# A change to a kernel

A Trainium2 kernel in raw Bass. Each change is traced through the code before it is run; then its result is given, and at the end why.

## The inputs

The reference program's inputs, by name, type and shape:

~~~text
x: float32 [64, 128, 128]
adj: float32 [64, 128, 128]
L0_gnn_W: float32 [128, 128]
L0_gnn_a: float32 [256]
L1_gnn_W: float32 [128, 128]
L1_gnn_a: float32 [256]
L2_gnn_W_l: float32 [128, 128]
L2_gnn_W_r: float32 [128, 128]
L2_gnn_w_attn: float32 [16]
L3_gnn_widths: float32 [20]
L3_gnn_offsets: float32 [20]
L3_gnn_w_in2f: float32 [128, 128]
L3_gnn_fw1: float32 [20, 128]
L3_gnn_fb1: float32 [128]
L3_gnn_fw2: float32 [128, 128]
L3_gnn_fb2: float32 [128]
L3_gnn_ow1: float32 [128, 128]
L3_gnn_ob1: float32 [128]
L3_gnn_ow2: float32 [128, 128]
L3_gnn_ob2: float32 [128]
~~~

## The kernel

This version passes the check below. Parts that the changes do not touch are left out, as marked.

~~~python
import math
from contextlib import ExitStack
import concourse.bass as bass
from concourse import mybir
FP32 = mybir.dt.float32
BF16 = mybir.dt.bfloat16
I32 = mybir.dt.int32
ALU = mybir.AluOpType
ACT = mybir.ActivationFunctionType
X = mybir.AxisListType.X
B = 64
N = 128
F = 128
H = 8
FH = F // H
R = 20
SLOPE = 0.2
EPS = 1e-5
LOG2 = math.log(2.0)
CUTOFF = 5.0
CUT0 = 1.0
CUT1 = 0.5 * (math.cos(math.pi / CUTOFF) + 1.0)
QUAD = 4
QUADS = B // QUAD
MASKED = 1.0e30
ROUNDER = 1.5 * 2.0 ** 23
RING = 4
STEPS = 8
LAST_STAGE = 4
X3_KEPT = 16 + 16 * B // 2
HE = FH + 1
TILES = 16
DVE_TILES = [9] * STEPS
ACT_TILES = [2, 1, 2, 1, 2, 1, 2, 1]
class Item:
    def __init__(self, turn, offset, body=RING, total=B):
        self.turn, self.offset, self.body, self.total = turn, offset, body, total
        self.static = isinstance(turn, int)
        self.slot4, self.slot2 = offset % 4, offset % 2
    def there(self):
        return not self.static or 0 <= self.body * self.turn + self.offset < self.total
    def count(self, per_item=1, plus=0):
        return (self.body * per_item) * self.turn + (per_item * self.offset + plus)
    def loads(self, slots=RING):
        return (16 * self.body // slots) * self.turn + 16 * (self.offset // slots + 1)
    def columns(self, width=F):
        start = (self.body * width) * self.turn + width * self.offset
        return slice(start, start + width) if self.static else bass.ds(start, width)
    def pick(self, array):
        if self.static:
            return array[self.body * self.turn + self.offset]
        return array[bass.ds(self.body * self.turn + self.offset, 1)].rearrange("a n f -> (a n) f")
class Chain:
    def __init__(self, semaphore, names, turns):
        self.semaphore, self.names, self.turns = semaphore, names.split(), turns
    def after(self, name, outer, turn=0):
        stages = len(self.names)
        index = 0 if name == "start" else self.names.index(name) + 1
        return (stages * self.turns + 1) * outer + stages * turn + (index + 1)
GRAPH_STAGES = """
    turned0 turned0_kept projected0 h0 scores0 edges0 masked0 max0 probs0 probsT0 probsT0_kept attended0 recip0 weight0
# ... lines 62 to 70 left out
PAIR_STAGES = "added lrelu summed kept"
ROW_STAGES = """
    offset squares exponents rest radial hidden bias abs exp ln softplus ssp filter
    size cosine raised cut weighed messages kept"""
def wait(engine, semaphore, value, most=None):
    if isinstance(value, int):
        if value <= 0:
            return
        if most is not None:
            value = min(value, most)
    engine.wait_ge(semaphore, value)
def build(nc, x, adj, W0, a0, W1, a1, W_l, W_r, w_attn, widths, offsets, w_in2f, fw1, fb1, fw2, fb2,
          ow1, ob1, ow2, ob2, ident_in, heads_in, out):
    ctx = ExitStack()
    with ctx:
        def sb(name, shape, dt=FP32):
            return ctx.enter_context(nc.sbuf_tensor(name, shape, dt))
        def sem(name):
            return ctx.enter_context(nc.semaphore(name))
# ... lines 90 to 114 left out
        filt = sb("filt", [F, 12])
        halves = sb("halves", [N, QUAD])
        epses = sb("epses", [N, QUAD])
        brow = sb("brow", [1, 2, F])
        rowb = sb("rowb", [N, F])
# ... lines 120 to 147 left out
        Z = sb("Z", [F, 2, 4, TILES, N])
# ... lines 149 to 166 left out
        bank = [ctx.enter_context(nc.psum_tensor(f"bank{i}", [128, 512], FP32)) for i in range(8)]
        X0, X1, X2, T = bank[0], bank[1], bank[2], bank[3]
        GL = bank[4:6]
        E = bank[6:8]
# ... lines 171 to 242 left out
        s_e2 = sem("prob2_done")
        s_pT = sem("prob2_transposed")
        s_pC = sem("pT_copied")
        s_at2 = sem("attended2")
        s_rs2 = sem("recip2")
        s_nm2 = sem("att2_done")
        s_act2 = sem("act2_done")
        s_sm2 = sem("sum2_done")
        s_st2 = sem("stats2")
        s_ag2 = sem("var2")
        s_ve2 = sem("var2_eps")
        s_rd2 = sem("rstd2")
        s_x3 = sem("x3_done")
        s_x3k = [sem(f"x3_kept{i}") for i in range(2)]
        s_x3T = sem("x3_adj_transposed")
        s_x3C = sem("x3_adj_copied")
        s_y3 = sem("y3_projected")
        s_y3C = sem("y3_copied")
        s_ag3 = sem("aggregated3")
        s_ys = sem("ysum_done")
        s_agC = sem("agg_kept")
        s_cst = sem("minus_half_set")
        s_bz = sem("out_hidden")
        s_bzb = sem("out_hidden_bias")
        s_ba = sem("out_abs")
        s_be = sem("out_exp")
        s_bl = sem("out_log")
        s_bmx = sem("out_ssp")
        s_bo = sem("out_projected")
        s_xr = sem("out_row_added")
        s_br = sem("out_residual")
        s_bs = sem("out_stats")
        s_bv = sem("out_var")
        s_bve = sem("out_var_eps")
        s_brd = sem("out_rstd")
        s_bnb = sem("out_shift")
        s_by = sem("out_normed")
        s_store = [sem(f"stored{i}") for i in range(4)]
        space = Z[:, :, :, :, :].rearrange("p a b c j -> p (a b c j)")
        def last(k):
            return space[:, k * 4 * QUAD * N:(k + 1) * 4 * QUAD * N].rearrange("p (a n) -> p a n", a=4)
        absz, expz, lnz, ssp, res, fin = (last(k) for k in range(6))
        mom = sb("mom", [N, 4, QUAD, 16])
        block = ctx.enter_context(nc.Block())
        def bcast(ap, shape):
            return ap.to_broadcast(shape)
        hidden = [X0, X1, GL[0], GL[1]]
        outs = [X2, T, E[0], E[1]]
        def in_last_phase(engine, period):
            for turn in range(2):
                for u in range(4):
                    period(turn, u)
            with engine.Fori(2, QUADS // 4) as turn:
                for u in range(4):
                    period(turn, u)
            for u in range(4):
                period(QUADS // 4, u)
        def fours_of(turn, u):
            return (Item(turn, u - k, 4, QUADS) for k in range(5))
        def last_phase_sync(sp):
            def period(turn, u):
                a, b, c, d, e = fours_of(turn, u)
                if e.there():
                    source = fin[:, e.slot4, :].rearrange("p (g f) -> p g f", g=QUAD)
                    if e.static:
                        first = QUAD * (4 * e.turn + e.offset)
                        to = out[first:first + QUAD]
                    else:
                        to = out[bass.ds(QUAD * 4 * e.turn + QUAD * e.offset, QUAD)]
                    wait(sp, s_by, e.count(plus=1))
                    sp.dma_start(to.rearrange("g n f -> n g f"), source).then_inc(s_store[e.slot4], 16)
            in_last_phase(sp, period)
            for k in range(4):
                sp.wait_ge(s_store[k], 16 * QUADS // 4)
        def last_phase_tensor(pe):
            mm = nc.tensor.matmul
            pe.wait_ge(s_agC, B)
            pe.wait_ge(s_e2, 2 * B)
            def period(turn, u):
                a, b, c, d, e = fours_of(turn, u)
                if a.there():
                    mm(hidden[a.slot4][:, :], ow1s[:, :], agg_all[:, a.columns(QUAD * N)], start=True, stop=True)\
                        .then_inc(s_bz, 1)
                if c.there():
                    wait(pe, s_bmx, c.count(plus=1))
                    for g in range(QUAD):
                        ins = mm(outs[c.slot4][:, g * F:(g + 1) * F], ssp[:, c.slot4, g * N:(g + 1) * N], ow2s[:, :],
                                 start=True, stop=True)
                    ins.then_inc(s_bo, 1)
            in_last_phase(pe, period)
        def last_phase_scalar(act):
            A = nc.scalar.activation
            nc.scalar.preload_act_table_set("natural_log_exp_and_others")
            def period(turn, u):
                a, b, c, d, e = fours_of(turn, u)
                def normed(groups):
                    for g in groups:
                        ins = A(fin[:, e.slot4, g * F:(g + 1) * F], res[:, e.slot4, g * F:(g + 1) * F], ACT.Identity,
                                scale=mom[:, e.slot4, g, 9:10], bias=mom[:, e.slot4, g, 10:11])
                    return ins
                if b.there():
                    wait(act, s_bz, b.count(plus=1))
                    wait(act, s_zu, B * STEPS)
                    A(absz[:, b.slot4, :], hidden[b.slot4][:, :], ACT.Abs, bias=vec[:, 6:7]).then_inc(s_ba, 1)
                if e.there():
                    wait(act, s_bnb, e.count(plus=1))
                    wait(act, s_store[e.slot4], e.loads(4) - 16)
                    normed((0,))
                if b.there():
                    wait(act, s_ba, b.count(plus=1))
                    A(expz[:, b.slot4, :], absz[:, b.slot4, :], ACT.Exp, scale=-1.0).then_inc(s_be, 1)
                if e.there():
                    normed((1,))
                if b.there():
                    wait(act, s_be, b.count(plus=1))
                    A(lnz[:, b.slot4, :], expz[:, b.slot4, :], ACT.Ln, bias=1.0).then_inc(s_bl, 1)
                if e.there():
                    normed((2, 3)).then_inc(s_by, 1)
            in_last_phase(act, period)
        def last_phase_vector(dve):
            V = nc.vector
            dve.wait_ge(s_x3k[0], X3_KEPT)
            dve.wait_ge(s_x3k[1], X3_KEPT)
            def period(turn, u):
                a, b, c, d, e = fours_of(turn, u)
                if e.there():
                    wait(dve, s_brd, e.count(plus=1))
                    V.scalar_tensor_tensor(mom[:, e.slot4, :, 10], mom[:, e.slot4, :, 6], -1.0,
                                           mom[:, e.slot4, :, 9], ALU.mult, ALU.mult).then_inc(s_bnb, 1)
                if d.there():
                    wait(dve, s_bo, d.count(plus=1))
                    wait(dve, s_xr, d.count(plus=1))
                    V.tensor_tensor(res[:, d.slot4, :], outs[d.slot4][:, :], x3_all[:, d.columns(QUAD * F)],
                                    ALU.add).then_inc(s_br, 1)
                    wait(dve, s_br, d.count(plus=1))
                    for g in range(QUAD):
                        ins = V.bn_stats(mom[:, d.slot4, g, 0:6], res[:, d.slot4, g * F:(g + 1) * F])
                    ins.then_inc(s_bs, 1)
                    wait(dve, s_bs, d.count(plus=1))
                if c.there():
                    wait(dve, s_bl, c.count(plus=1))
                    V.scalar_tensor_tensor(ssp[:, c.slot4, :], hidden[c.slot4][:, :], vec[:, 8:9], lnz[:, c.slot4, :],
                                           ALU.max, ALU.add).then_inc(s_bmx, 1)
                if d.there():
                    for g in range(QUAD):
                        ins = V.bn_aggr(mom[:, d.slot4, g, 6:8], mom[:, d.slot4, g, 0:6])
                    ins.then_inc(s_bv, 1)
            in_last_phase(dve, period)
        def last_phase_pool(pool):
            G = nc.gpsimd
            pool.wait_ge(s_x3k[0], X3_KEPT)
            pool.wait_ge(s_x3k[1], X3_KEPT)
            def period(turn, u):
                a, b, c, d, e = fours_of(turn, u)
                if b.there():
                    kept = x3_all[:, b.columns(QUAD * F)].rearrange("p (g f) -> p g f", g=QUAD)
                    G.tensor_tensor(kept, kept, bcast(rowb[:, :].rearrange("p (k f) -> p k f", k=1), [N, QUAD, F]),
                                    ALU.add).then_inc(s_xr, 1)
                if d.there():
                    wait(pool, s_bv, d.count(plus=1))
                    G.tensor_tensor(mom[:, d.slot4, :, 8], mom[:, d.slot4, :, 7], epses[:, :], ALU.add)\
                        .then_inc(s_bve, 1)
                    wait(pool, s_bve, d.count(plus=1))
                    G.tensor_tensor(mom[:, d.slot4, :, 9], mom[:, d.slot4, :, 8], halves[:, :], ALU.pow)\
                        .then_inc(s_brd, 1)
            in_last_phase(pool, period)
        s_verdict = sem("verdict_parts")
        s_vsum = sem("verdict_summed")
        s_flag = sem("flag_ready")
        s_gx = sem("general_x_loaded")
        s_ga = sem("general_adj_loaded")
        s_gd = sem("general_rows_loaded")
        s_gout = sem("general_out_stored")
        graph = Chain(sem("general_graph_stages"), GRAPH_STAGES, 1)
        pairs = Chain(sem("general_pair_stages"), PAIR_STAGES, N // 4)
        rows3 = Chain(sem("general_row_stages"), ROW_STAGES, N // 4)
        used = [0]
        def room(cols):
            used[0] += cols
            assert used[0] <= 2 * 4 * TILES * N
            return space[:, used[0] - cols:used[0]]
        g_x = [room(F) for _ in range(5)]
        g_adj, g_adjT, g_xT, g_dst0 = (room(N) for _ in range(4))
        g_h = room(F + 1)
        g_score, g_edge, g_masked, g_prob, g_probT = (room(N) for _ in range(5))
        g_norm, g_mix, g_act, g_sum = (room(F) for _ in range(4))
        g_small = room(64)
        g_gl, g_gr, g_grn = (room(N) for _ in range(3))
        g_pair, g_pairL = room(4 * N), room(4 * N)
        g_e, g_e2 = room(H * N), room(H * N)
        g_none = room(N)
        g_sgn = room(H)
        g_d, g_dif, g_rad, g_z, g_y, g_w = (room(4 * N) for _ in range(6))
        g_turn, g_whole, g_cut = (room(4 * N) for _ in range(3))
        g_yT, g_agg = room(N), room(N)
        g_bias = room(1)
        def four(ap):
            return ap.rearrange("p (q j) -> p q j", j=N)
        def general_sync(sp):
            every_row = adj.rearrange("g i j -> (g i) j")
            with sp.Fori(0, B) as g:
                sp.dma_start(g_x[0], x[bass.ds(g, 1)].rearrange("a n f -> (a n) f")).then_inc(s_gx, 16)
                sp.dma_start(g_adj, adj[bass.ds(g, 1)].rearrange("a n f -> (a n) f")).then_inc(s_ga, 16)
                with sp.Fori(0, N // 4) as i:
                    four_rows = every_row[bass.ds(N * g + 4 * i, 4)].rearrange("(a q) j -> a q j", a=1)
                    sp.wait_ge(rows3.semaphore, rows3.after("start", g, i))
                    sp.dma_start(four(g_d), four_rows.to_broadcast([N, 4, N])).then_inc(s_gd, 16)
                sp.wait_ge(graph.semaphore, graph.after("layer3", g))
                sp.dma_start(out[bass.ds(g, 1)].rearrange("a n f -> (a n) f"), g_x[4]).then_inc(s_gout, 16)
                sp.wait_ge(s_gout, 16 * g + 16)
                sp.sem_inc(graph.semaphore, 1)
        def general_tensor(pe):
            mm = nc.tensor.matmul
            turn = nc.tensor.transpose
            done = graph.semaphore
            with pe.Fori(0, B) as g:
# ... lines 459 to 482 left out
                with pe.Fori(0, N // 4) as i:
                    pe.wait_ge(pairs.semaphore, pairs.after("lrelu", g, i))
                    for k in range(4):
                        ins = mm(X1[:, k * H:(k + 1) * H], g_pairL[:, k * N:(k + 1) * N], g_sgn,
                                 start=True, stop=True)
                    ins.then_inc(pairs.semaphore, 1)
                pe.wait_ge(done, graph.after("pairs", g))
                for h in range(H):
                    ins = turn((X0, X1)[h // 4][:, h % 4 * N:(h % 4 + 1) * N],
                               g_e.rearrange("p (i h) -> p i h", h=H)[:, :, h], ident[:, :])
                ins.then_inc(done, 1)
                pe.wait_ge(done, graph.after("sums2", g))
                for h in range(H):
                    ins = turn((X0, X1)[h // 4][:, h % 4 * N:(h % 4 + 1) * N], g_e2[:, h * N:(h + 1) * N],
                               ident[:, :])
                ins.then_inc(done, 1)
                pe.wait_ge(done, graph.after("probsT2_kept", g))
                for h in range(H):
                    ins = mm(X2[:, h * FH:(h + 1) * FH], g_e[:, h * N:(h + 1) * N], g_grn[:, h * FH:(h + 1) * FH],
                             start=True, stop=True)
                ins.then_inc(done, 1)
                pe.wait_ge(done, graph.after("layer2", g))
                turn(X0[:, 0:N], g_x[3], ident[:, :]).then_inc(done, 1)
# ... lines 506 to 517 left out
        def general_scalar(act):
            A = nc.scalar.activation
            done = graph.semaphore
            with act.Fori(0, B) as g:
                for layer in range(2):
# ... lines 523 to 525 left out
                    act.wait_ge(done, graph.after(f"h{layer}", g))
                    A(g_score, X0[:, 2 * F:2 * F + N], (ACT.Tanh, ACT.Identity)[layer], bias=g_h[:, F:F + 1])\
                        .then_inc(done, 1)
                    act.wait_ge(done, graph.after(f"max{layer}", g))
                    A(g_prob, g_masked, ACT.Exp, bias=g_small[:, 0:1], accum_out=g_small[:, 1:2]).then_inc(done, 1)
                    act.wait_ge(done, graph.after(f"probsT{layer}", g))
                    A(g_probT, X2[:, 0:N], ACT.Copy).then_inc(done, 1)
# ... lines 533 to 538 left out
                with act.Fori(0, N // 4) as i:
                    act.wait_ge(pairs.semaphore, pairs.after("summed", g, i))
                    A(g_e[:, bass.ds(4 * H * i, 4 * H)], X1[:, 0:4 * H], ACT.Copy).then_inc(pairs.semaphore, 1)
                act.wait_ge(done, graph.after("shifted2", g))
                A(g_e, g_e2, ACT.Exp).then_inc(done, 1)
# ... lines 544 to 550 left out
                with act.Fori(0, N // 4) as i:
                    act.wait_ge(rows3.semaphore, rows3.after("rest", g, i))
                    A(g_rad[0:R, :], g_dif[0:R, :], ACT.Exp).then_inc(rows3.semaphore, 1)
                    act.wait_ge(rows3.semaphore, rows3.after("bias", g, i))
                    A(g_y, g_z, ACT.Abs).then_inc(rows3.semaphore, 1)
                    act.wait_ge(rows3.semaphore, rows3.after("abs", g, i))
                    A(g_y, g_y, ACT.Exp, scale=-1.0).then_inc(rows3.semaphore, 1)
                    act.wait_ge(rows3.semaphore, rows3.after("exp", g, i))
                    A(g_y, g_y, ACT.Ln, bias=1.0).then_inc(rows3.semaphore, 1)
                    act.wait_ge(rows3.semaphore, rows3.after("filter", g, i))
                    A(g_turn, g_turn, ACT.Abs).then_inc(rows3.semaphore, 1)
                    act.wait_ge(rows3.semaphore, rows3.after("size", g, i))
                    A(g_turn, g_turn, ACT.Sin, scale=-2.0 * math.pi, bias=g_bias[:, 0:1]).then_inc(rows3.semaphore, 1)
                act.wait_ge(done, graph.after("bias3", g))
                A(g_mix, g_norm, ACT.Abs).then_inc(done, 1)
                act.wait_ge(done, graph.after("abs3", g))
                A(g_mix, g_mix, ACT.Exp, scale=-1.0).then_inc(done, 1)
                act.wait_ge(done, graph.after("exp3", g))
                A(g_mix, g_mix, ACT.Ln, bias=1.0).then_inc(done, 1)
        def general_pool(pool):
            G = nc.gpsimd
            done = graph.semaphore
            with pool.Fori(0, B) as g:
                for layer in range(4):
                    pool.wait_ge(done, graph.after(f"var{layer}", g))
                    G.tensor_tensor(g_small[:, 10:11], g_small[:, 9:10], epses[:, 0:1], ALU.add).then_inc(done, 1)
                    pool.wait_ge(done, graph.after(f"vareps{layer}", g))
                    G.tensor_tensor(g_small[:, 11:12], g_small[:, 10:11], halves[:, 0:1], ALU.pow).then_inc(done, 1)
        def general_vector(dve):
            V = nc.vector
            done = graph.semaphore
            def normalize(g, layer):
                dve.wait_ge(done, graph.after(f"added{layer}", g))
                V.bn_stats(g_small[:, 2:8], g_sum).then_inc(done, 1)
                dve.wait_ge(done, graph.after(f"moments{layer}", g))
                dve.sem_inc(done, 1)
                V.bn_aggr(g_small[:, 8:10], g_small[:, 2:8]).then_inc(done, 1)
                dve.wait_ge(done, graph.after(f"rstd{layer}", g))
                V.tensor_scalar(g_x[layer + 1], g_sum, g_small[:, 8:9], g_small[:, 11:12],
                                ALU.subtract, ALU.mult).then_inc(done, 1)
# ... lines 591 to 595 left out
            with dve.Fori(0, B) as g:
# ... lines 597 to 637 left out
                dve.wait_ge(done, graph.after("projected2_kept", g))
                dve.sem_inc(pairs.semaphore, 1)
                with dve.Fori(0, N // 4) as i:
                    dve.wait_ge(pairs.semaphore, pairs.after("start", g, i))
                    V.tensor_tensor(four(g_pair), bcast(g_gl.rearrange("p (a j) -> p a j", a=1), [F, 4, N]),
                                    bcast(g_gr[:, bass.ds(4 * i, 4)].rearrange("p (a k) -> p a k", k=1), [F, 4, N]),
                                    ALU.add).then_inc(pairs.semaphore, 1)
                    dve.wait_ge(pairs.semaphore, pairs.after("added", g, i))
                    V.scalar_tensor_tensor(g_pairL, g_pair, SLOPE, g_pair, ALU.mult, ALU.max)\
                        .then_inc(pairs.semaphore, 1)
                dve.wait_ge(pairs.semaphore, pairs.after("kept", g, N // 4 - 1))
                dve.sem_inc(done, 1)
                dve.wait_ge(done, graph.after("turned_scores2", g))
                for k in range(2):
# ... lines 652 to 681 left out
                dve.wait_ge(done, graph.after("projected3_kept", g))
                dve.sem_inc(rows3.semaphore, 1)
                with dve.Fori(0, N // 4) as i:
                    step = rows3.semaphore
# ... lines 686 to 689 left out
                    V.tensor_scalar(g_cut, g_d, CUTOFF, None, ALU.is_lt).then_inc(step, 1)
                    dve.wait_ge(step, rows3.after("offset", g, i))
                    V.tensor_tensor(g_dif[0:R, :], g_dif[0:R, :], g_dif[0:R, :], ALU.mult)
                    V.tensor_scalar(g_whole, g_turn, ROUNDER, None, ALU.add).then_inc(step, 1)
# ... lines 694 to 713 left out
                    dve.wait_ge(step, rows3.after("messages", g, i))
                    V.tensor_reduce(g_agg[:, bass.ds(4 * i, 4)], four(g_y), X, ALU.add).then_inc(step, 1)
                dve.wait_ge(rows3.semaphore, rows3.after("kept", g, N // 4 - 1))
                dve.sem_inc(done, 1)
                dve.wait_ge(done, graph.after("hidden3", g))
                V.tensor_scalar(g_norm, X0[:, 0:N], vec[:, 6:7], None, ALU.add).then_inc(done, 1)
                dve.wait_ge(done, graph.after("ln3", g))
                V.scalar_tensor_tensor(g_act, g_norm, 0.0, g_mix, ALU.max, ALU.add).then_inc(done, 1)
                dve.wait_ge(done, graph.after("output3", g))
                V.tensor_tensor(g_sum, X2[:, 0:F], g_x[3], ALU.add).then_inc(done, 1)
                normalize(g, 3)
        def find_verdict(dve):
            V = nc.vector
            dve.wait_ge(s_ck2, B)
            dve.wait_ge(s_lc, B)
            dve.wait_ge(s_xaC, B)
            V.tensor_reduce(verdict[:, 0:1], chk_all[:, :], X, ALU.max)
            V.tensor_reduce(verdict[:, 1:2], sum_all[:, :], X, ALU.min)
            V.tensor_reduce(verdict[:, 2:3], deg_all[:, :], X, ALU.min).then_inc(s_verdict, 1)
            dve.wait_ge(s_verdict, 1)
            V.tensor_scalar(verdict[:, 3:4], verdict[:, 0:1], 0.0, None, ALU.is_gt)
            V.tensor_scalar(verdict[:, 4:6], verdict[:, 1:3], 0.0, None, ALU.is_le).then_inc(s_verdict, 1)
            dve.wait_ge(s_vsum, 1)
            V.tensor_reduce(verdict[0:1, 6:7], X0[0:1, 0:3], X, ALU.add).then_inc(s_verdict, 1)
            dve.wait_ge(s_verdict, 3)
            V.tensor_copy(flag[:, :], verdict[0:1, 6:7]).then_inc(s_flag, 1)
        def sum_verdict(pe):
            pe.wait_ge(s_verdict, 2)
            nc.tensor.matmul(X0[0:1, 0:3], ones[:, 0:1], verdict[:, 3:6], start=True, stop=True).then_inc(s_vsum, 1)
        def where_needed(engine, general):
            engine.wait_ge(s_flag, 1)
            count = engine.value_load(flag[0:1, 0:1])
            with engine.If(count > 0):
                general(engine)
        LOADS = 0
        weights = [(ident[:, :], ident_in), (heads[:, :], heads_in), (w0x[:, 0:F], W0), (w1x[:, 0:F], W1),
                   (raw[:, 0, :], W_l), (raw[:, 1, :], W_r), (win[:, :], w_in2f), (w1f[:, :], fw1),
                   (w2f[:, :], fw2), (ow1s[:, :], ow1), (ow2s[:, :], ow2),
                   (vec[:, 0:1], a0.rearrange("(f k) -> f k", k=1)[0:F]),
                   (vec[:, 1:2], a0.rearrange("(f k) -> f k", k=1)[F:2 * F]),
                   (vec[:, 2:3], a1.rearrange("(f k) -> f k", k=1)[0:F]),
                   (vec[:, 3:4], a1.rearrange("(f k) -> f k", k=1)[F:2 * F]),
                   (vec[:, 4:5], fb1.rearrange("(f k) -> f k", k=1)),
                   (vec[:, 5:6], fb2.rearrange("(f k) -> f k", k=1)),
                   (vec[:, 6:7], ob1.rearrange("(f k) -> f k", k=1)),
                   (radial[:, 0:1], widths.rearrange("(f k) -> f k", k=1)),
                   (radial[:, 1:2], offsets.rearrange("(f k) -> f k", k=1)),
                   (brow[:, 1, :], ob2.rearrange("(k f) -> k f", k=1))]
        weights += [(vec[FH * h:FH * (h + 1), 7:8], w_attn.rearrange("(f k) -> f k", k=1)) for h in range(H)]
        LOADS = len(weights)
        def load_first(sp, g):
            wait(sp, s_sm0, g.count(plus=-3), B)
            sp.dma_start(xin[:, g.slot4, :], g.pick(x)).then_inc(s_x[g.slot4], 16)
            wait(sp, s_ck, g.count(plus=-3), B)
            wait(sp, s_xaT, g.count(plus=-3), B)
            sp.dma_start(adj_a[:, g.slot4, :], g.pick(adj)).then_inc(s_aa[g.slot4], 16)
        @block.sync
        def _(sp):
            for to, source in weights:
                sp.dma_start(to, source).then_inc(s_w, 16)
            for k in range(2):
                sp.sem_inc(s_x3k[k], 16)
            sp.sem_inc(s_x3T, 1)
            def period(fours, u):
                g = Item(fours, u)
                if g.there():
                    load_first(sp, g)
                g = Item(fours, u - 1)
                if g.there():
                    wait(sp, s_x3T, g.count(plus=-2))
                    sp.dma_start(adj_b[:, g.slot4, :], g.pick(adj)).then_inc(s_ab[g.slot4], 16)
                g = Item(fours, u - 4)
                if g.there():
                    wait(sp, s_x3, g.count(plus=1))
                    sp.dma_start(x3_all[:, g.columns()], x3[:, g.slot2, :]).then_inc(s_x3k[g.slot2], 16)
            for u in range(RING):
                period(0, u)
            with sp.Fori(1, B // RING) as fours:
                for u in range(RING):
                    period(fours, u)
            for u in range(LAST_STAGE):
                period(B // RING, u)
            for k in range(2):
                sp.wait_ge(s_x3k[k], X3_KEPT)
            last_phase_sync(sp)
            where_needed(sp, general_sync)
        @block.tensor
        def _(pe):
            mm = nc.tensor.matmul
            pe.wait_ge(s_w, 16 * LOADS)
            nc.tensor.transpose(X0[:, 0:F], w0x[:, 0:F], ident[:, :])
            nc.tensor.transpose(X0[:, F:2 * F], w1x[:, 0:F], ident[:, :]).then_inc(s_wT, 1)
            pe.wait_ge(s_wTC, 1)
            mm(X1[:, 0:2], raw[:, 2, :], vec[:, 0:2], start=True, stop=True)
            mm(X1[:, 2:4], raw[:, 3, :], vec[:, 2:4], start=True, stop=True).then_inc(s_wa, 1)
            pe.wait_ge(s_scl, 1)
            nc.tensor.transpose(X2[:, 0:F], raw[:, 4, :], ident[:, :])
            nc.tensor.transpose(X2[:, F:2 * F], raw[:, 5, :], ident[:, :])
            nc.tensor.transpose(X2[:, 2 * F:3 * F], raw[:, 1, :], ident[:, :]).then_inc(s_wlr, 1)
            pe.wait_ge(s_rad, 1)
            pe.wait_ge(s_ones, 1)
            mm(T[:, 0:2], w1f[:, :], radial[:, 6:8], start=True, stop=True)
            mm(T[0:1, F:2 * F], ones[:, 0:1], ow2s[:, :], start=True, stop=True).then_inc(s_hid, 1)
            pe.wait_ge(s_row, 1)
            mm(X1[:, 0:F], act1[:, 0, :], ow2s[:, :], start=True, stop=False)
            mm(X1[:, 0:F], ones[0:1, :], brow[0:1, 0, :], start=False, stop=True).then_inc(s_row, 1)
            pe.wait_ge(s_ssp, 1)
            mm(T[:, 2:4], w2f[:, :], filt[:, 6:8], start=True, stop=True).then_inc(s_fil, 1)
            pe.wait_ge(s_ready, 1)
            def pair_sums(g, step):
                half, t = step // 4, step % 4
                wait(pe, s_zv, g.count(STEPS, step + 1))
                wait(pe, s_za, g.count(STEPS, step + 1))
                wait(pe, s_zp, g.count(STEPS, step + 1))
                if t == 0:
                    wait(pe, s_e2, g.count(2, half - 1))
                for c in range(4):
                    last = mm(E[half][32 * c:32 * c + 32, :], ssum[:, t, :],
# ... lines 832 to 834 left out
                if t < 3:
                    return
                if half == 0:
                    wait(pe, s_mb, g.count(plus=1))
# ... lines 839 to 845 left out
            def transpose_probs(g, half):
                wait(pe, s_e2, g.count(2, half + 1))
                wait(pe, s_pC, g.count(2, half))
                for q in range(4):
                    last = nc.tensor.transpose(T[:, q * N:(q + 1) * N], prob2[:, half, q, :], ident[:, :])
                last.then_inc(s_pT, 1)
            def period(fours, u):
                a, b, c, d, e = (Item(fours, u - k) for k in range(5))
                if a.there():
                    pe.wait_ge(s_x[a.slot4], a.loads())
                    pe.wait_ge(s_aa[a.slot4], a.loads())
                    wait(pe, s_grx, a.count(plus=-1))
                    nc.tensor.transpose(X0[:, 0:N], xin[:, a.slot4, :], ident[:, :])
                    nc.tensor.transpose(X0[:, N:2 * N], adj_a[:, a.slot4, :], ident[:, :]).then_inc(s_xaT, 1)
                if e.there():
                    wait(pe, s_x3, e.count(plus=1))
                    pe.wait_ge(s_ab[e.slot4], e.loads())
                    wait(pe, s_mx1, e.count(plus=4), B)
                    nc.tensor.transpose(X2[:, 0:N], x3[:, e.slot2, :], ident[:, :])
# ... lines 865 to 943 left out
        def _(act):
            A = nc.scalar.activation
# ... lines 946 to 951 left out
            act.wait_ge(s_soft, 1)
            A(filt[:, 2:4], filt[:, 2:4], ACT.Exp, scale=-1.0).then_inc(s_soft, 1)
            act.wait_ge(s_soft, 2)
            A(filt[:, 4:6], filt[:, 2:4], ACT.Ln, bias=1.0).then_inc(s_soft, 1)
            act.wait_ge(s_ready, 1)
            nc.scalar.preload_act_table_set("exp_and_others")
            def tiles(g, step):
                half, t = step // 4, step % 4
                wait(act, s_zu, g.count(STEPS, step + 1 - STEPS))
                for k in range(DVE_TILES[step], DVE_TILES[step] + ACT_TILES[step]):
                    i = 8 * k + step
                    A(Z[:, half, t, k, :], gl[:, g.slot2, :], ACT.Relu, bias=gr[:, g.slot2, i:i + 1])
            def finish_tiles(g, step):
                half, t = step // 4, step % 4
                first = DVE_TILES[step] + ACT_TILES[step]
                wait(act, s_zp, g.count(STEPS, step + 1))
                A(Z[:, half, t, first:TILES, :], Z[:, half, t, first:TILES, :], ACT.Relu).then_inc(s_za, 1)
            def exps(g, half):
                wait(act, s_mx2, g.count(2, half + 1))
                wait(act, s_pT, g.count(2, half - 1))
                for q in range(4):
                    ins = A(prob2[:, half, q, :], E[half][:, q * N:(q + 1) * N], ACT.Exp,
                            bias=negmax[:, g.slot2, half * 4 + q:half * 4 + q + 1])
                ins.then_inc(s_e2, 1)
            def copy_probs(g, half):
                wait(act, s_pT, g.count(2, half + 1))
                wait(act, s_at2, g.count())
                A(pT[:, :, :, half, :].rearrange("p c q k -> p q c k"),
                  T[:, :].rearrange("p (q c k) -> p q c k", q=4, c=4), ACT.Copy).then_inc(s_pC, 1)
            def period(fours, u):
                a, b, c, d, e = (Item(fours, u - k) for k in range(5))
                on = c.there()
                if d.there():
# ... lines 985 to 996 left out
                if b.there():
                    wait(act, s_d1, b.count(plus=1))
                    A(prob1[:, b.slot2, :], dif1[:, b.slot2, :], ACT.Exp, scale=1.0 - SLOPE,
                      bias=small[:, b.slot2, 23:24]).then_inc(s_e1, 1)
                if e.there():
                    wait(act, s_x3T, e.count(plus=2))
# ... lines 1003 to 1009 left out
                if a.there():
                    wait(act, s_h0, a.count(plus=1))
                    A(tanh0[:, a.slot2, :], X0[:, 256:384], ACT.Tanh,
                      bias=h0[:, a.slot2, F + 1:F + 2]).then_inc(s_th, 1)
                if b.there():
                    wait(act, s_at1, b.count(plus=1))
# ... lines 1016 to 1025 left out
                if e.there():
                    wait(act, s_ag3, e.count(plus=1))
                    A(ysum[:, e.slot2, :], X2[:, 256:257], ACT.Copy, scale=filt[:, 8:9]).then_inc(s_ys, 1)
                if d.there():
                    exps(d, 1)
# ... lines 1031 to 1033 left out
                if e.there():
                    wait(act, s_ys, e.count(plus=1))
                    A(agg_all[:, e.columns()], X2[:, 128:256], ACT.Identity, scale=filt[:, 9:10],
                      bias=ysum[:, e.slot2, :]).then_inc(s_agC, 1)
                if d.there():
                    copy_probs(d, 1)
# ... lines 1040 to 1059 left out
                if a.there():
                    wait(act, s_h1, a.count(plus=1))
                    A(relu1[:, a.slot2, :], X1[:, 256:384], ACT.Relu,
                      bias=h1[:, a.slot2, F + 1:F + 2]).then_inc(s_u1, 1)
                if b.there():
                    wait(act, s_p2, b.count(plus=1))
# ... lines 1066 to 1070 left out
                    A(gr[:, b.slot2, :], X0[:, 0:N], ACT.Copy).then_inc(s_gr, 1)
                    A(ngr[:, b.slot2, :], X0[:, 0:N], ACT.Copy, scale=-1.0).then_inc(s_ngr, 1)
                    A(grx[:, b.slot2, :, 0:FH], X0[:, N:2 * N].rearrange("p (h f) -> p h f", h=H),
                      ACT.Copy).then_inc(s_grx, 1)
                if a.there():
                    wait(act, s_mx1, a.count(plus=1))
                    A(max1[:, a.slot2, :], X1[:, 256:384], ACT.Relu,
                      bias=small[:, a.slot2, 20:21]).then_inc(s_m1, 1)
                if on:
                    finish_tiles(c, 6)
# ... lines 1081 to 1093 left out
        def _(dve):
            V = nc.vector
# ... lines 1096 to 1166 left out
            def tiles(g, step):
                half, t = step // 4, step % 4
                count = DVE_TILES[step]
                wait(dve, s_zu, g.count(STEPS, step + 1 - STEPS))
                minus_gr = ngr[:, g.slot2, :].rearrange("p (i s) -> p i s", s=8)[:, 0:count, step:step + 1]
                V.tensor_tensor(Z[:, half, t, 0:count, :],
                                bcast(GL[g.slot2][:, 0:N].rearrange("p (a j) -> p a j", a=1), [F, count, N]),
                                bcast(minus_gr, [F, count, N]), ALU.max).then_inc(s_zv, 1)
            def moments(g, data, at, s_data, s_stats):
                wait(dve, s_data, g.count(plus=1))
                V.bn_stats(small[:, g.slot2, at:at + 6], data).then_inc(s_stats, 1)
            def variance(g, at, s_var):
                V.bn_aggr(small[:, g.slot2, at + 6:at + 8], small[:, g.slot2, at:at + 6]).then_inc(s_var, 1)
            def period(fours, u):
                a, b, c, d, e = (Item(fours, u - k) for k in range(5))
                on = c.there()
                if on:
# ... lines 1184 to 1186 left out
                if a.there():
                    dve.wait_ge(s_aa[a.slot4], a.loads())
                    wait(dve, s_ck2, a.count(plus=-1))
                    V.scalar_tensor_tensor(chk[:, a.slot2, :], adj_a[:, a.slot4, :], -1.0, adj_a[:, a.slot4, :],
# ... lines 1191 to 1276 left out
                if d.there():
                    wait(dve, s_rd2, d.count(plus=1))
                    wait(dve, s_x3k[d.slot2], d.loads(2))
                    V.tensor_scalar(x3[:, d.slot2, :], sum2[:, d.slot2, :], small[:, d.slot2, 54:55],
                                    small[:, d.slot2, 57:58], ALU.subtract, ALU.mult).then_inc(s_x3, 1)
# ... lines 1282 to 1299 left out
        def _(pool):
            G = nc.gpsimd
# ... lines 1302 to 1304 left out
            def tiles(g, step):
                half, t = step // 4, step % 4
                first = DVE_TILES[step] + ACT_TILES[step]
                wait(pool, s_zu, g.count(STEPS, step + 1 - STEPS))
                minus_gr = ngr[:, g.slot2, :].rearrange("p (i s) -> p i s", s=8)[:, first:TILES, step:step + 1]
                G.tensor_tensor(Z[:, half, t, first:TILES, :], bcast(gl[:, g.slot2:g.slot2 + 1, :], [F, TILES - first, N]),
                                bcast(minus_gr, [F, TILES - first, N]), ALU.subtract).then_inc(s_zp, 1)
            def rstd(g, at, s_var, s_eps, s_rstd):
                wait(pool, s_var, g.count(plus=1))
                G.tensor_tensor(small[:, g.slot2, at + 8:at + 9], small[:, g.slot2, at + 7:at + 8], epses[:, 0:1],
                                ALU.add).then_inc(s_eps, 1)
                wait(pool, s_eps, g.count(plus=1))
                G.tensor_tensor(small[:, g.slot2, at + 9:at + 10], small[:, g.slot2, at + 8:at + 9], halves[:, 0:1],
                                ALU.pow).then_inc(s_rstd, 1)
            def period(fours, u):
                a, b, c, d, e = (Item(fours, u - k) for k in range(5))
                on = c.there()
                if on:
                    wait(pool, s_gl, c.count(plus=1))
                    wait(pool, s_ngr, c.count(plus=1))
                    for step in range(4):
                        tiles(c, step)
                if c.there():
                    pool.wait_ge(s_ab[c.slot4], c.loads())
                    wait(pool, s_sc, c.count(2, -2))
                if a.there():
                    wait(pool, s_e0, a.count(plus=1))
                    wait(pool, s_at0, a.count(plus=-1))
                    G.tensor_tensor(prob0[:, a.slot2, :], exp0[:, a.slot2, :], xa[:, a.slot2, N:2 * N], ALU.mult)\
                        .then_inc(s_pr0, 1)
                if c.there():
                    G.tensor_scalar(maskb[:, c.slot2, :], adj_b[:, c.slot4, :], MASKED, -MASKED, ALU.mult, ALU.add)\
                        .then_inc(s_mb, 1)
                if b.there():
                    rstd(b, 32, s_ag1, s_ve1, s_rd1)
                if on:
                    tiles(c, 4)
                if a.there():
                    rstd(a, 0, s_ag0, s_ve0, s_rd0)
                if on:
                    tiles(c, 5)
                    tiles(c, 6)
                if d.there():
                    rstd(d, 48, s_ag2, s_ve2, s_rd2)
                if on:
                    tiles(c, 7)
# ... lines 1351 to 1359 left out
_INS = ["x", "adj", "L0_gnn_W", "L0_gnn_a", "L1_gnn_W", "L1_gnn_a", "L2_gnn_W_l", "L2_gnn_W_r", "L2_gnn_w_attn",
        "L3_gnn_widths", "L3_gnn_offsets", "L3_gnn_w_in2f", "L3_gnn_fw1", "L3_gnn_fb1", "L3_gnn_fw2", "L3_gnn_fb2",
        "L3_gnn_ow1", "L3_gnn_ob1", "L3_gnn_ow2", "L3_gnn_ob2"]
def kernel(**inputs):
# ... lines 1364 to 1373 left out
    for name, a in arrays.items():
        args.append(nc.dram_tensor(name, a.shape, _mybir.dt.from_np(a.dtype), kind="ExternalInput").ap())
    out = nc.dram_tensor("out_dram", (B, N, F), FP32, kind="ExternalOutput").ap()
    build(nc, *args, out)
    r = _run(nc, [arrays], core_ids=[0])
    return r.results[0]["out_dram"]
~~~

## The check

Each version is built for the chip and then run in the instruction-level simulator with its race detector on. The run must end, and the outputs must be finite and agree with the reference within bounds. A version can fail by a data race, a semaphore race, a deadlock, NaN or inf, wrong values, a read of memory that it has not written, or a refusal by the build. The simulator fills memory that was never written with NaN and refuses most reads of bytes that still belong to an earlier tile.

## Change 1, to the kernel above

~~~diff
--- before.py
+++ after.py
@@ -295,22 +295,22 @@
             with engine.Fori(2, QUADS // 4) as turn:
                 for u in range(4):
                     period(turn, u)
-            for u in range(4):
+            for u in range(5):
                 period(QUADS // 4, u)
         def fours_of(turn, u):
-            return (Item(turn, u - k, 4, QUADS) for k in range(5))
+            return (Item(turn, u - k, 4, QUADS) for k in range(6))
         def last_phase_sync(sp):
             def period(turn, u):
-                a, b, c, d, e = fours_of(turn, u)
-                if e.there():
-                    source = fin[:, e.slot4, :].rearrange("p (g f) -> p g f", g=QUAD)
-                    if e.static:
-                        first = QUAD * (4 * e.turn + e.offset)
+                a, b, c, d, e, f = fours_of(turn, u)
+                if f.there():
+                    source = fin[:, f.slot4, :].rearrange("p (g f) -> p g f", g=QUAD)
+                    if f.static:
+                        first = QUAD * (4 * f.turn + f.offset)
                         to = out[first:first + QUAD]
                     else:
-                        to = out[bass.ds(QUAD * 4 * e.turn + QUAD * e.offset, QUAD)]
-                    wait(sp, s_by, e.count(plus=1))
-                    sp.dma_start(to.rearrange("g n f -> n g f"), source).then_inc(s_store[e.slot4], 16)
+                        to = out[bass.ds(QUAD * 4 * f.turn + QUAD * f.offset, QUAD)]
+                    wait(sp, s_by, f.count(plus=1))
+                    sp.dma_start(to.rearrange("g n f -> n g f"), source).then_inc(s_store[f.slot4], 16)
             in_last_phase(sp, period)
             for k in range(4):
                 sp.wait_ge(s_store[k], 16 * QUADS // 4)
@@ -319,7 +319,7 @@
             pe.wait_ge(s_agC, B)
             pe.wait_ge(s_e2, 2 * B)
             def period(turn, u):
-                a, b, c, d, e = fours_of(turn, u)
+                a, b, c, d, e, f = fours_of(turn, u)
                 if a.there():
                     mm(hidden[a.slot4][:, :], ow1s[:, :], agg_all[:, a.columns(QUAD * N)], start=True, stop=True)\
                         .then_inc(s_bz, 1)
@@ -334,29 +334,29 @@
             A = nc.scalar.activation
             nc.scalar.preload_act_table_set("natural_log_exp_and_others")
             def period(turn, u):
-                a, b, c, d, e = fours_of(turn, u)
+                a, b, c, d, e, f = fours_of(turn, u)
                 def normed(groups):
                     for g in groups:
-                        ins = A(fin[:, e.slot4, g * F:(g + 1) * F], res[:, e.slot4, g * F:(g + 1) * F], ACT.Identity,
-                                scale=mom[:, e.slot4, g, 9:10], bias=mom[:, e.slot4, g, 10:11])
+                        ins = A(fin[:, f.slot4, g * F:(g + 1) * F], res[:, f.slot4, g * F:(g + 1) * F], ACT.Identity,
+                                scale=mom[:, f.slot4, g, 9:10], bias=mom[:, f.slot4, g, 10:11])
                     return ins
                 if b.there():
                     wait(act, s_bz, b.count(plus=1))
                     wait(act, s_zu, B * STEPS)
                     A(absz[:, b.slot4, :], hidden[b.slot4][:, :], ACT.Abs, bias=vec[:, 6:7]).then_inc(s_ba, 1)
-                if e.there():
-                    wait(act, s_bnb, e.count(plus=1))
-                    wait(act, s_store[e.slot4], e.loads(4) - 16)
+                if f.there():
+                    wait(act, s_bnb, f.count(plus=1))
+                    wait(act, s_store[f.slot4], f.loads(4) - 16)
                     normed((0,))
                 if b.there():
                     wait(act, s_ba, b.count(plus=1))
                     A(expz[:, b.slot4, :], absz[:, b.slot4, :], ACT.Exp, scale=-1.0).then_inc(s_be, 1)
-                if e.there():
+                if f.there():
                     normed((1,))
                 if b.there():
                     wait(act, s_be, b.count(plus=1))
                     A(lnz[:, b.slot4, :], expz[:, b.slot4, :], ACT.Ln, bias=1.0).then_inc(s_bl, 1)
-                if e.there():
+                if f.there():
                     normed((2, 3)).then_inc(s_by, 1)
             in_last_phase(act, period)
         def last_phase_vector(dve):
@@ -364,11 +364,7 @@
             dve.wait_ge(s_x3k[0], X3_KEPT)
             dve.wait_ge(s_x3k[1], X3_KEPT)
             def period(turn, u):
-                a, b, c, d, e = fours_of(turn, u)
-                if e.there():
-                    wait(dve, s_brd, e.count(plus=1))
-                    V.scalar_tensor_tensor(mom[:, e.slot4, :, 10], mom[:, e.slot4, :, 6], -1.0,
-                                           mom[:, e.slot4, :, 9], ALU.mult, ALU.mult).then_inc(s_bnb, 1)
+                a, b, c, d, e, f = fours_of(turn, u)
                 if d.there():
                     wait(dve, s_bo, d.count(plus=1))
                     wait(dve, s_xr, d.count(plus=1))
@@ -379,6 +375,10 @@
                         ins = V.bn_stats(mom[:, d.slot4, g, 0:6], res[:, d.slot4, g * F:(g + 1) * F])
                     ins.then_inc(s_bs, 1)
                     wait(dve, s_bs, d.count(plus=1))
+                if e.there():
+                    wait(dve, s_brd, e.count(plus=1))
+                    V.scalar_tensor_tensor(mom[:, e.slot4, :, 10], mom[:, e.slot4, :, 6], -1.0,
+                                           mom[:, e.slot4, :, 9], ALU.mult, ALU.mult).then_inc(s_bnb, 1)
                 if c.there():
                     wait(dve, s_bl, c.count(plus=1))
                     V.scalar_tensor_tensor(ssp[:, c.slot4, :], hidden[c.slot4][:, :], vec[:, 8:9], lnz[:, c.slot4, :],
@@ -393,7 +393,7 @@
             pool.wait_ge(s_x3k[0], X3_KEPT)
             pool.wait_ge(s_x3k[1], X3_KEPT)
             def period(turn, u):
-                a, b, c, d, e = fours_of(turn, u)
+                a, b, c, d, e, f = fours_of(turn, u)
                 if b.there():
                     kept = x3_all[:, b.columns(QUAD * F)].rearrange("p (g f) -> p g f", g=QUAD)
                     G.tensor_tensor(kept, kept, bcast(rowb[:, :].rearrange("p (k f) -> p k f", k=1), [N, QUAD, F]),
~~~

### Trace

1. The hunks, in order.
- `in_last_phase`: the drain goes from 4 to 5 static periods at turn `QUADS // 4` = 4, for all engines.
- `fours_of`: yields six items, k = 0..5; `f` lags `a` by five.
- `last_phase_sync`: the store moves from `e` to `f`; touches `fin`, `s_by`, `s_store`.
- `last_phase_tensor`: unpacking only.
- `last_phase_scalar`: `normed` and its waits move from `e` to `f`; touches `fin`, `res`, `mom` columns 9 and 10, `s_bnb`, `s_store`, `s_by`.
- `last_phase_vector`: the shift op (`s_brd` wait, `mom` column 10, `s_bnb`) stays on `e` but moves behind the `d` statistics and ahead of `c`.
- `last_phase_pool`: unpacking only.

2. Does every item get every stage exactly once? QUADS = 64/4 = 16. Period p is 4·turn + u; periods 0..7 are static, 8..15 looped, 16..20 static. `f` handles p − 5: −5..2 in the static start (negatives fail `there()`), 3..10 in the loop, 11..15 in the drain. At turn 4, u = 4, `a` to `e` are items 20, 19, 18, 17, 16, all refused, and `f` has offset −1, item 15. The coverage is complete.

3. Do the slots and counts of `f` hold for offset −5? `slot4` is (−5) % 4 = 3, and item 3 belongs in slot 3. `loads(4)` is 16·turn + 16·(−5//4 + 1) = 16·turn − 16; at turn 2 that is 16, less 16 is 0, a wait already met, since slot 3 had no store. At turn 3 the item is 7 and the value is 16, its first store. For item 15: 16·4 + 0 − 16 = 48, three prior stores. `f.count(plus=1)` at turn 2 is 8 − 5 + 1 = 4. The DRAM start is 32 − 20 = 12, four graphs per item, item 3. These indices are right, and the final `16 * QUADS // 4` = 64 is reached on each slot.

4. Can the engines block one another? In period p the DVE waits for `s_bo` of item p − 3, issued by the PE in period p − 1 after `s_bmx` of p − 3, itself made by the DVE in period p − 1. It then waits for `s_brd` of p − 4, which Pool raises after `s_bv` of p − 4 from DVE period p − 1. Then `s_bl` of p − 2, from ACT period p − 1. ACT in period p waits for `s_bnb` of p − 5, from DVE period p − 1. SP waits for `s_by` of p − 5. All dependencies point to earlier work, so no cycle forms here.

5. Does the moved shift op still see its data? It reads `mom` columns 6 and 9 of item p − 4. Column 9 is covered by `wait(dve, s_brd, e.count(plus=1))`, and Pool reached that only after `s_bv`, which covers column 6. The preceding `bn_stats` writes slot (p − 3) % 4, columns 0:6, a different slot. The operand forms are unchanged.

6. With `normed` one period later, are the slots it reads still released before reuse? First `fin`: the new write waits on `s_store[f.slot4]` for the former store. That closes `fin` against the DMA.

7. Next `mom` columns 9 and 10. ACT reads item j in period j + 5. Column 10 of item j + 4 is written by the DVE in period j + 8. The DVE's `c` in period j + 7 waited for `s_bl` of j + 5, incremented by the Ln in ACT period j + 6, behind all `normed` of item j. Column 9 is written by Pool after `s_bv` of j + 4, incremented in DVE period j + 7 after that same `c` wait. Both are covered, given ACT's strict FIFO as the Trainium skill's TensorE page states it.

8. Now `res`. The writer is `V.tensor_tensor(res[:, d.slot4, :], ...)`, for item j + 4 in DVE period j + 7. The reader is `normed` for item j in ACT period j + 5. Take j = 0, slot 0. ACT period 5 runs in order: Abs(4), `normed((0,))` of item 0, Exp(4), `normed((1,))`, Ln(4) with `.then_inc(s_bl, 1)` making it 5, then `normed((2, 3))` of item 0 with `s_by`.

9. What has the DVE seen before writing `res` slot 0 for item 4? In period 6, `c` is item 4 and waits for `s_bl` ≥ 5, which is exactly Ln(4). Period 7 begins with `d` = item 4: waits for `s_bo` ≥ 5 and `s_xr` ≥ 5, then writes all 512 columns of slot 0. The `c` of period 7, which waits for `s_bl` ≥ 6, stands after this write. So the `s_bl` chain covers groups 0 and 1, ahead of Ln(4), but not groups 2 and 3, issued behind it.

10. Does another chain reach `normed((2, 3))` of item 0? `s_bo` for item 4 comes from the PE, which waits for `s_bmx` of item 4, a DVE result of period 6, resting again on Ln(4). `s_xr` comes from Pool's `b`, with no ACT wait. `s_brd` of item 2, the last one seen by then, comes from Pool after `s_bv`, also without ACT. `s_by` is waited on only by SP, and `s_store` only by ACT and SP. Nothing orders the write after the read. In the old placement `normed((2, 3))` of item 0 ran in period 4, ahead of Ln(4) in period 5, so the same wait released all four groups.

11. Is it the same in the loop? For j = 6: `normed((2, 3))` of item 6 follows Ln(10) in period 11; the DVE writes `res` slot 2 for item 10 in period 13, having seen `s_bl` ≥ 11, which is Ln(10). The last reuse, j = 11 with item 15, is alike. In real time the DVE max-add, four matmuls and the wait to the next period usually leave ACT time to finish, so values may well stay correct, yet the ordering is missing on every trip.

12. PSUM `hidden`: the PE writes item i + 4 in period i + 4 before its `c` wait; period i + 3 waited `s_bmx` of item i + 1, after max-add(i), which waited for Ln(i) behind Abs(i). For `outs`, item i + 4 in period i + 6 waits for `s_bmx` of i + 4, from DVE period i + 6, after the DVE read `outs` of item i in period i + 3. Both close and are independent of `normed`.

13. Parts of the general path and earlier phases are left out; the verdict does not need them. The store, counts, drain and `mom` hold. The one fault is the unordered pair on `res`: ACT's read of groups 2 and 3 of item j against the DVE's write of item j + 4. A detector that follows semaphore order should report it first, at item 4 over item 0; wrong values from it are unlikely beforehand. The forecast is a data race.

Verdict before the run: it fails with a data race (chance of passing: 6 in 100).

### Result

The version failed with a data race.

~~~text
RaceCondition: Single-core race (core 0)
WRITE(Z) without proper synchronization with prior op READ(Z) which is Activation instruction #3222, but this WRITE is only synchronized with Activation instructions through #3221.
Prior Instruction I-2743 : ACT Activation out=[dt.float32@Z_set+10496:[[16384, 128], [1, 128]]] in=[dt.float32@Z_set+8448:[[16384, 128], [1, 128]], dt.float32@mom_set+42:[[256, 128], [1, 1]], dt.float32@mom_set+41:[[256, 128], [1, 1]], 0] func=ActivationFunctionType.Identity 
Current Instruction I-3907 : DVE TensorTensor wait:S[out_row_added]>=5 out=[dt.float32@Z_set+8192:[[16384, 128], [1, 512]]] in=[dt.float32@bank2_set:[[512, 128], [1, 512]], dt.float32@x3_all_set+2048:[[8192, 128], [1, 512]]] op=AluOpType.add  update:S[out_residual]++1
~~~

## Trying a fix

Steps 8 to 10 found this: I-2743 reads `Z_set+8448`, group 2 of `res` slot 0, and I-3907, at `out_row_added` 5, overwrites the slot from 8192; ACT #3222 lies past the covered #3221. The DVE write needs the fourth-previous item's `s_by`; waiting there keeps the later `normed`.

~~~diff
--- before.py
+++ after.py
@@ -369,4 +369,5 @@
                     wait(dve, s_bo, d.count(plus=1))
                     wait(dve, s_xr, d.count(plus=1))
+                    wait(dve, s_by, d.count(plus=-3))
                     V.tensor_tensor(res[:, d.slot4, :], outs[d.slot4][:, :], x3_all[:, d.columns(QUAD * F)],
                                     ALU.add).then_inc(s_br, 1)
~~~

For item i the wait asks for i − 3, completing all `normed` of item i − 4. ACT raises it in period i + 1, the DVE asks in i + 3, so no cycle forms. It also covers `mom` column 9 for item 15, where `c` is absent in DVE period 18 and `s_bl` cannot cover `normed((2, 3))` of item 11. Counts of zero or less are skipped, and looped counts start at 2. The general path is the remaining risk. Chance of passing: 94 in 100.

The patched version passed the check.

The pass confirms that the wait on `s_by` orders the `res` write behind `normed((2, 3))`; the version was not run on a chip. The patch cures the fault and keeps `normed` on `f`. The DVE's write, and what stands behind it on the DVE, now waits for all reads of the slot's former item. By the code it also orders the writes of `mom` columns 9 and 10 for item 15, which no run tested alone; the try names column 9 only. No other printed place needs mending.

## Why change 1 failed

The rule that decides the case is that one engine's write is ordered behind another engine's read only by a semaphore reached after that read. It follows from the Trainium skill's architecture page, by which the engines synchronize only through semaphores. Before the change, `normed` on `e` stood ahead of the Ln that the DVE had waited for, so `s_bl` protected all four groups.

A chip lacks the order too: that page calls unsynchronized concurrent access to the same memory a real hazard. Whether timing would expose it is not run.

Step 7 holds only while `c` is there in DVE period j + 7. For j = 11 that is period 18, where `c` would be item 16 and `c.there()` is false. The DVE's last `s_bl` wait is then for Ln(15), ahead of `normed((2, 3))` of item 11, so Pool's write of column 9 for item 15 was unordered too, and so was the DVE's write of column 10 in period 19, until the patch put `s_by` ahead of `s_bv`.

The trace in hindsight. The forecast of a data race was right, and steps 8 to 10 decided it. The open doubt over whether the detector would report this pair is settled. Step 11's view that ACT usually finishes in time is a guess about timing, not run. Step 13 calls `res` the one fault and says that `mom` holds, but by the code the last reuse of `mom` columns 9 and 10 was open as well, which step 7 calls covered. The failing run stopped before it could show this, and the patched version, which passed, closes both with one wait. The `hidden` and `outs` arguments rest on the code; the pass agrees with them.

To carry over. When a pipeline stage is delayed by one period, check every slot it reads, in the last periods too: a semaphore raised by an instruction on the same engine may now be raised before the delayed read, so the slot's next writer is no longer held back by it.
